# Gated cross-attention and gated normalised linear layer with low-rank weight update

A Trainium2 kernel in raw Bass, and a series of changes to it. Each change is traced through the code, then its result is given.

The kernel walks `T` = 64 tiles of 128 rows, four batches of 16. For each tile the tensor engine multiplies the transposed `xT` by `wc`, which holds the gated weight and the centred context columns, so one pass gives both the linear product and the attention scores. The vector and scalar engines turn the scores into a softmax, and its transposed probabilities multiply `stacks` to add the context to the row and to its product; the pool engine forms the low parts of `xT`, the inverse deviations `rs` and most of `x1_bias`. Products live in a ring of three `y_ps` pairs of PSUM banks beside `a_ps` and `c_ps`. Each engine has its own program, and counted semaphores such as `xl_ready`, `s_ready`, `pT_hi`, `pT_lo` and `out_ready` order them, with a specially arranged tail for the last three tiles.

## The inputs

The reference program's inputs, by name, type and shape:

~~~text
x: float32 [4, 2048, 512]
ctx_1024: float32 [4, 77, 512]
g_xattn: float32 [1]
g_ffn: float32 [1]
L0_ffn_W: float32 [512, 512]
L0_ffn_b: float32 [512]
L0_ffn_lora_down: float32 [4, 100]
L0_ffn_lora_up: float32 [50, 4]
L0_ffn_down_aux: float32 [100, 512]
L0_ffn_up_aux: float32 [512, 50]
~~~

## The kernel

This version passes the check below.

~~~python
from contextlib import ExitStack
import concourse.bass as bass
from concourse import mybir
F32 = mybir.dt.float32
F32R = mybir.dt.float32r
ALU = mybir.AluOpType
ACT = mybir.ActivationFunctionType
AX = mybir.AxisListType
P = 128
EPS = 1e-5
XRING = 8
UNIT = 2
ORING = 4
TRING = 4
YRING = 3
def build_kernel(nc, x, xt_in, ctx_in, W, b, low_in, low_out, out):
    B, S, D = x.shape
    V = ctx_in.shape[1]
    LR = low_in.shape[1] - D
    U = low_out.shape[0]
    LQ = 32
    KC = D // P
    TB = S // P
    T = B * TB
    HB = XRING
    STATS, ROWS, CENTRE, TURN, PRODUCT, TAKE, SWITCH = HB, HB + 1, HB + 2, HB + 3, HB + 4, HB + 5, 2 * HB - 1
    H = D // 2
    VP = V + 1
    Q = P // 2
    R = VP - Q
    K0 = 96 + R
    DMAS = 5
    FIRST = DMAS + 1
    TAIL = 48
    PACK = (VP, V + TAIL, 2 * V - TAIL)
    BY = 16
    assert TB == 2 * HB and VP + R <= 96 and D == 512 and B == 4 and TAIL % BY == 0 and V <= PACK[2] <= PACK[1] <= P
    x_units = x.rearrange("b (u p n) d -> (b u) p n d", p=P, n=UNIT)
    out_units = out.rearrange("b (u p n) d -> (b u) p n d", p=P, n=UNIT)
    with ExitStack() as stack:
        def sb(name, shape, dt=F32):
            return stack.enter_context(nc.sbuf_tensor(name, shape, dt))
        def ps(name, shape, dt=F32):
            return stack.enter_context(nc.psum_tensor(name, shape, dt))
        def sem(name):
            return stack.enter_context(nc.semaphore(name))
        ident = sb("ident", [P, P])
        wc = sb("wc", [P, KC, 2, D + VP], F32R)
        xT = sb("xT", [P, TRING, 2, KC, P], F32R)
        low_in_sb = sb("low_in_sb", [low_in.shape[0], LR + D])
        low_out_sb = sb("low_out_sb", [U, LR + D])
        v_hi = sb("v_hi", [P, 2 * D], F32R)
        v_lo = sb("v_lo", [P, 2 * D], F32R)
        stacks = sb("stacks", [P, 2, 2, 2 * D], F32R)
        ct = sb("ct", [P, 2, 2, KC, P], F32R)
        w_all = sb("w_all", [P, 2 + KC * D])
        up_st = sb("up_st", [LR, D], F32R)
        dn_st = sb("dn_st", [LR, D], F32R)
        c_rows = sb("c_rows", [P, D])
        c_cent = sb("c_cent", [P, D])
        b_row = sb("b_row", [P, D])
        pT = sb("pT", [P, 2, 2, P], F32R)
        p_ext = sb("p_ext", [P, 2, 1 + 2 * V])
        tg = sb("tg", [P, 2])
        tg_row = sb("tg_row", [P, 1])
        half_neg = sb("half_neg", [P, 2])
        eps = sb("eps", [P, 2])
        c_bn = sb("c_bn", [P, 6])
        c_mv = sb("c_mv", [P, 2])
        bn = sb("bn", [P, 2, 6])
        stat = sb("stat", [P, 4, 3])
        stat_eps = sb("stat_eps", [P, 4, 2])
        rs = sb("rs", [P, 4, 2])
        s_max = sb("s_max", [P, 2])
        neg_max = sb("neg_max", [P, 2])
        e_sum = sb("e_sum", [P, 2])
        e_inv = sb("e_inv", [P, 2])
        x1_sum = sb("x1_sum", [P, 2])
        x1_nmean = sb("x1_nmean", [P, 2])
        expd = sb("expd", [P, 2, Q + V - 1])
        bias_g = sb("bias_g", [P, D])
        x1 = sb("x1", [P, 2, D])
        x1_bias = sb("x1_bias", [P, 4, D])
        o_sb = sb("o_sb", [P, ORING, D])
        squares = sb("squares", [P, 2, D])
        x_sb = sb("x_sb", [P, XRING, D])
        xt_raw = sb("xt_raw", [P, XRING // UNIT, UNIT, KC, P])
        w_part = w_all[:, 2:2 + KC * D].rearrange("p (c o i) -> p c o i", c=KC, o=KC)
        y_ps = ps("y_ps", [P, YRING, 2, D])
        a_ps = ps("a_ps", [P, D])
        c_ps = ps("c_ps", [P, D])
        ct_all = c_ps[:, :].rearrange("p (c v) -> p c v", c=KC)
        def ct_ps(n):
            return ct_all[:, :, 0:PACK[n]]
        def ct_part(n, part):
            return ct[:, n % 2, part, :, 0:PACK[n]]
        def y_half(k, h):
            if k == T - 1 and h == 1:
                return c_ps[:, :]
            return y_ps[:, k % YRING, h, :]
        def spare():
            return y_ps[:, (T - 1) % YRING, 1, :]
        def a_bank(k):
            return spare() if k == T - 1 else a_ps[:, :]
        def y_both(k):
            return y_ps[:, k % YRING, :, 0:H]
        def scores(k):
            return y_half(k, 1)[:, H:H + V]
        def p_transposed(k):
            if k == T - 1:
                return c_ps[:, H + VP:H + VP + P]
            if k == T - 2:
                return spare()[:, 0:P]
            return y_half(k, 0)[:, H:H + P]
        def twice(k):
            e = expd[:, k % 2, 0:1]
            return bass.AP(tensor=e.tensor, offset=e.offset, ap=[e.ap[0], [Q - 1, 2], [1, V]])
        def cw_ps(n):
            return a_ps[0:VP, :] if n == 0 else c_ps[0:PACK[n], :]
        def up_bank():
            return y_ps[0:LR, 0, 0, :]
        def w_bank(c):
            return y_ps[:, 1 + c // 2, c % 2, :]
        ld_x = [sem(f"ld_x{i}") for i in range(XRING // UNIT)]
        st_o = [sem(f"st_o{i}") for i in range(ORING // UNIT)]
        ld_w = [sem(f"ld_w{i}") for i in range(KC)]
        ld_b, ld_in, ld_out, ld_ctx = (sem(n) for n in ("ld_b", "ld_in", "ld_out", "ld_ctx"))
        zeroed, ident_ok, tg_ok, biasg_ok = (sem(n) for n in ("zeroed", "ident_ok", "tg_ok", "biasg_ok"))
        low_mm, dn_hi_ok, dn_ok, up_hi_ok, up_ok = (
            sem(n) for n in ("low_mm", "dn_hi_ok", "dn_ok", "up_hi_ok", "up_ok"))
        w_tr, w_hi_ok, w_lo_ok = (sem(n) for n in ("w_tr", "w_hi_ok", "w_lo_ok"))
        ld_first_xt, row0_ok, row_gate, row_gate_ok = (sem(n) for n in ("ld_first_xt", "row0_ok", "row_gate", "row_gate_ok"))
        c_own, c_centred, c_tr, ct_hi_ok, ct_lo_ok = (sem(n) for n in ("c_own", "c_centred", "c_tr", "ct_hi_ok", "ct_lo_ok"))
        c_cols, cw_mm, v_hi_ok, v_lo_ok = (sem(n) for n in ("c_cols", "cw_mm", "v_hi_ok", "v_lo_ok"))
        stacked = [sem(f"stacked{i}") for i in range(2)]
        ld_xt = [sem(f"ld_xt{i}") for i in range(XRING // UNIT)]
        xh_ready, xl_ready, x_done = (sem(n) for n in ("xh_ready", "xl_ready", "x_done"))
        bn_ok, mv_ready, rs_own, rs_ready = (sem(n) for n in ("bn_ok", "mv_ready", "rs_own", "rs_ready"))
        max_own, nmax_ready, exp_done, inv_ready, p_ready = (
            sem(n) for n in ("max_own", "nmax_ready", "exp_done", "inv_ready", "p_ready"))
        expd_ok, x0_hi, first_hi, first_lo = (sem(n) for n in ("expd_ok", "x0_hi", "first_hi", "first_lo"))
        s_ready, pt_ready, pT_hi, pT_lo, a_ready, y_ready = (
            sem(n) for n in ("s_ready", "pt_ready", "pT_hi", "pT_lo", "a_ready", "y_ready"))
        last_x1b_ready, last_mean = (sem(n) for n in ("last_x1b_ready", "last_mean"))
        x1_ready, nmean_ready, var1_ready, x1b_ready, out_ready = (
            sem(n) for n in ("x1_ready", "nmean_ready", "var1_ready", "x1b_ready", "out_ready"))
        def all_tiles(step, prep, until=T + 1):
            for t in range(until):
                step(t, t)
                if t % TB >= HB and t < T - 2 * TB:
                    prep(t // TB + 1, t % TB)
        def switches(t, k):
            return t % TB == k and t < T - TB
        def packs(t, k):
            return t % TB == k and t < T - 2 * TB
        def columns_done(n):
            return 2 * n + 2 + (2 if n >= 2 else 0)
        def real(t):
            return 0 <= t < T
        def first(t, n):
            return t < n
        def x_landed(eng, t, k):
            eng.wait_ge(ld_x[k % XRING // UNIT], 16 * (unit_turn(t, k, XRING) + 1))
        def xt_landed(eng, t, k):
            if t == 0:
                eng.wait_ge(ld_first_xt, 16)
            else:
                eng.wait_ge(ld_xt[k % XRING // UNIT], 16 * (unit_turn(t, k, XRING) + 1))
        def stack_landed(n):
            return 16 * (FIRST, DMAS + 2, FIRST + 3 + DMAS + 1, 2 * DMAS + 2)[n]
        def unit_turn(t, k, ring):
            return t // ring
        block = stack.enter_context(nc.Block())
        def load_w(eng, c):
            at, end = 2 + c * D if c else 0, 2 + (c + 1) * D
            eng.dma_start(w_all[:, at:end], W[:, at:end]).then_inc(ld_w[c], 16)
        @block.sync
        def _(sp):
            def load_x(u, slot):
                sp.dma_start(x_sb[:, UNIT * slot:UNIT * slot + UNIT, :],
                             x_units[u:u + 1].rearrange("o p n d -> p (o n) d")).then_inc(ld_x[slot], 16)
            def load_xt(u, slot):
                sp.dma_start(xt_raw[:, slot:slot + 1, :, :, :].rearrange("p o n c r -> p (o n c r)"),
                             xt_in[u:u + 1].rearrange("o p e -> p (o e)")).then_inc(ld_xt[slot], 16)
            def load_ctx(n):
                at = V + (n - 1) * PACK[1]
                cut = PACK[n] // BY * BY
                for a, z in ((0, cut), (cut, PACK[n])):
                    sp.dma_start(c_rows[a:z, :], ctx_in.rearrange("b v d -> (b v) d")[at + a:at + z, :])\
                        .then_inc(ld_ctx, 16)
            def copy(n, rows, s, source, at, cols):
                sp.dma_start(stacks[rows, n % 2, s, cols].bitcast(F32),
                             source[at:at + rows.stop - rows.start, cols].bitcast(F32)).then_inc(stacked[n % 2], 16)
            def stack_hi(n, at, cols):
                lead = 1 if n else 0
                copy(n, slice(lead, VP), 0, v_hi, at, cols)
                copy(n, slice(96, K0), 0, v_hi, at + Q - lead, cols)
                copy(n, slice(lead, Q), 1, v_hi, at, cols)
            def stack_lo(n, at, cols):
                lead = 1 if n else 0
                copy(n, slice(VP, VP + R), 0, v_lo, at + Q - lead, cols)
                copy(n, slice(Q + lead, P), 1, v_lo, at, cols)
            def stack_row0():
                sp.wait_ge(first_hi, 2)
                sp.wait_ge(first_lo, 1)
                sp.wait_ge(stacked[0], stack_landed(0))
                for at, part in ((0, slice(0, 2)), (Q, slice(1, 2))):
                    sp.dma_start(stacks[at:at + 1, 1, part, :].bitcast(F32), stacks[at:at + 1, 0, part, :].bitcast(F32))\
                        .then_inc(stacked[1], 16)
            def stack_head(n):
                both = slice(0, 2 * D)
                copy(n, slice(1, 1 + TAIL), 0, v_hi, V, both)
                copy(n, slice(1, 1 + TAIL), 1, v_hi, V, both)
                copy(n, slice(Q + 1, Q + 1 + TAIL), 1, v_lo, V, both)
            def stack_rest(n):
                both = slice(0, 2 * D)
                rest = Q - 1 - TAIL
                copy(n, slice(1 + TAIL, Q), 0, v_hi, 0, both)
                copy(n, slice(Q, VP), 0, v_hi, rest, both)
                copy(n, slice(96, K0), 0, v_hi, rest, both)
                copy(n, slice(1 + TAIL, Q), 1, v_hi, 0, both)
                copy(n, slice(VP, VP + R), 0, v_lo, rest, both)
                copy(n, slice(Q + 1 + TAIL, P), 1, v_lo, 0, both)
            def first_stack_lo():
                sp.wait_ge(v_lo_ok, 2)
                sp.dma_start(stacks[VP:VP + R, 0, 0, D:2 * D].bitcast(F32), v_lo[Q:VP, D:2 * D].bitcast(F32))\
                    .then_inc(stacked[0], 16)
            def rows_cast(n):
                sp.wait_ge(v_hi_ok, 2 * n + 1)
                sp.wait_ge(v_lo_ok, 2 * n + 2)
            def unit(u):
                o, i, later = u % (ORING // UNIT), u % (XRING // UNIT), u + XRING // UNIT
                sp.wait_ge(out_ready, UNIT * u + UNIT)
                sp.dma_start(out_units[u].rearrange("p n d -> p (n d)"),
                             o_sb[:, UNIT * o:UNIT * o + UNIT, :].rearrange("p n d -> p (n d)")).then_inc(st_o[o], 16)
                if later < T // UNIT:
                    load_x(later, i)
                    sp.wait_ge(xl_ready, UNIT * u + UNIT)
                    load_xt(later, i)
            def load_x0t(n, done):
                sp.dma_start(xt_raw[:, 0, n, :, :].rearrange("p c r -> p (c r)"),
                             xt_in[0, :, n * D:n * D + D]).then_inc(done, 16)
            sp.dma_start(low_in_sb[:, :], low_in).then_inc(ld_in, 16)
            load_w(sp, 0)
            load_w(sp, 2)
            load_w(sp, 3)
            load_x(0, 0)
            load_x0t(1, ld_xt[0])
            load_xt(1, 1)
            load_x(1, 1)
            sp.dma_start(b_row[:, 0:D], b.partition_broadcast(P)).then_inc(ld_b, 16)
            sp.wait_ge(zeroed, 1)
            sp.wait_ge(v_hi_ok, 1)
            stack_hi(0, 0, slice(0, D))
            sp.wait_ge(v_lo_ok, 1)
            stack_lo(0, 0, slice(0, D))
            first_stack_lo()
            for u in range(2, XRING // UNIT):
                load_xt(u, u)
                load_x(u, u)
            NU = TB // UNIT
            for u in range(B * NU - 1):
                n, k = u // NU, u % NU
                if n < 2 and k == 1:
                    sp.wait_ge(v_lo_ok, 2 * n + 2)
                    load_ctx(n + 1)
                if n == 0 and k == 0:
                    stack_row0()
                if n == 0 and k == NU - 2:
                    rows_cast(1)
                    stack_hi(1, 0, slice(0, 2 * D))
                    stack_lo(1, 0, slice(0, 2 * D))
                if n == 1 and k == 1:
                    sp.wait_ge(y_ready, TB)
                    stack_head(2)
                if n == 1 and k == NU - 2:
                    rows_cast(2)
                    stack_rest(2)
                if n == 2 and k == 1:
                    sp.wait_ge(y_ready, 2 * TB)
                    stack_hi(3, V - TAIL, slice(0, 2 * D))
                    stack_lo(3, V - TAIL, slice(0, 2 * D))
                unit(u)
            sp.wait_ge(out_ready, T - 1)
            sp.dma_start(out_units[T // UNIT - 1][:, 0, :], o_sb[:, (T - 2) % ORING, :]).then_inc(st_o[-1], 16)
            for h in range(2):
                sp.wait_ge(out_ready, T + h)
                sp.dma_start(out_units[T // UNIT - 1][:, 1, h * H:(h + 1) * H],
                             o_sb[:, (T - 1) % ORING, h * H:(h + 1) * H]).then_inc(st_o[-1], 16)
            for i, s in enumerate(st_o):
                sp.wait_ge(s, 16 * (T // ORING) + (32 if i == len(st_o) - 1 else 0))
        @block.gpsimd
        def _(pool):
            pool.memset(ident[:, :], 0.0).then_inc(ident_ok, 1)
            pool.memset(half_neg[:, :], -0.5).then_inc(ident_ok, 1)
            pool.memset(eps[:, :], EPS).then_inc(ident_ok, 1)
            pool.wait_ge(ident_ok, 3)
            pool.affine_select(out=ident[:, :], in_=ident[:, :], compare_op=ALU.not_equal, fill=1.0,
                               base=0, pattern=[[-1, P]], channel_multiplier=1).then_inc(ident_ok, 1)
            pool.memset(c_rows[0:1, :], 0.0).then_inc(row0_ok, 1)
            pool.memset(stacks[:, :, 0, :].bitcast(F32), 0.0).then_inc(zeroed, 1)
            pool.memset(wc[:, :, :, D + V:D + VP].bitcast(F32), 0.0).then_inc(zeroed, 1)
            def x_lo(t, k):
                if t == 0:
                    pool.wait_ge(x0_hi, 1)
                else:
                    pool.wait_ge(xh_ready, t)
                pool.tensor_tensor(xT[:, k % TRING, 1, :, :], xt_raw[:, k % XRING // UNIT, k % UNIT, :, :],
                                   xT[:, k % TRING, 0, :, :].bitcast(F32), ALU.subtract).then_inc(xl_ready, 1)
            def step(t, k):
                if t == T - 3:
                    x_lo(t + 2, k + 2)
                if real(t - 1) and real(t):
                    j, q = (k - 1) % 2, (k - 1) % 4
                    if first(t - 1, 1):
                        pool.wait_ge(biasg_ok, 1)
                    pool.wait_ge(x1_ready, t)
                    if not first(t, 5):
                        pool.wait_ge(out_ready, t - 4)
                    pool.tensor_tensor(x1_bias[:, q, :], x1[:, j, :], bias_g[:, :], ALU.add).then_inc(x1b_ready, 1)
                if not real(t):
                    if real(t + 2):
                        x_lo(t + 2, k + 2)
                q, a, b = (k + 2) % 4, 0 if real(t + 2) else 1, 2 if real(t - 1) else 1
                if real(t - 1):
                    pool.wait_ge(var1_ready, t)
                if real(t + 2):
                    pool.wait_ge(mv_ready, t + 3)
                pool.tensor_tensor(stat_eps[:, q, a:b], stat[:, q, 1 + a:1 + b], eps[:, a:b], ALU.add).then_inc(rs_own, 1)
                pool.wait_ge(rs_own, t + 3)
                pool.tensor_tensor(rs[:, q, a:b], stat_eps[:, q, a:b], half_neg[:, a:b], ALU.pow).then_inc(rs_ready, 1)
                if real(t) and t < T - 3:
                    x_lo(t + 2, k + 2)
            def prep(n, k):
                pass
            xt_landed(pool, 0, 0)
            pool.tensor_copy(xT[:, 0, 0, :, :], xt_raw[:, 0, 0, :, :]).then_inc(x0_hi, 1)
            for k in (-2, -1):
                step(k, k)
            pool.wait_ge(ld_b, 16)
            pool.tensor_scalar(bias_g[:, :], b_row[:, 0:D], tg[:, 1:2], None, ALU.mult).then_inc(biasg_ok, 1)
            all_tiles(step, prep)
        @block.scalar
        def _(act):
            act.dma_start(c_rows[1:VP, :], ctx_in[0]).then_inc(ld_ctx, 16)
            act.dma_start(low_out_sb[:, :], low_out).then_inc(ld_out, 16)
            load_w(act, 1)
            act.dma_start(xt_raw[:, 0, 0, :, :].rearrange("p c r -> p (c r)"), xt_in[0, :, 0:D]).then_inc(ld_first_xt, 16)
            def ctx_rows_hi(n):
                act.wait_ge(ld_ctx, 32 * n + 16)
                if n == 0:
                    act.wait_ge(row0_ok, 1)
                    act.wait_ge(tg_ok, 1)
                else:
                    act.wait_ge(stacked[(n - 1) % 2], stack_landed(n - 1))
                if n == 2:
                    act.wait_ge(stacked[0], 16 * (FIRST + 3))
                act.activation(v_hi[0:PACK[n], 0:D], c_rows[0:PACK[n], :], ACT.Copy, scale=tg[0:PACK[n], 0:1]).then_inc(v_hi_ok, 1)
            def ctx_product_hi(n):
                act.wait_ge(cw_mm, n + 1)
                act.activation(v_hi[0:PACK[n], D:2 * D], cw_ps(n), ACT.Copy, scale=tg[0:PACK[n], 0:1]).then_inc(v_hi_ok, 1)
            def prep(n, k):
                if k == TURN:
                    act.wait_ge(c_tr, n + 1)
                    act.activation(ct_part(n, 0), ct_ps(n), ACT.Copy).then_inc(ct_hi_ok, 1)
            def ctx_columns(n):
                act.wait_ge(s_ready, TB * n)
                act.wait_ge(ct_lo_ok, min(n, 2) + 1)
                for part in range(2):
                    if n == 2:
                        act.activation(wc[:, :, part, D:D + TAIL], ct[:, 1, part, :, V:V + TAIL].bitcast(F32), ACT.Copy)\
                            .then_inc(c_cols, 1)
                        act.activation(wc[:, :, part, D + TAIL:D + V], ct[:, 0, part, :, 0:V - TAIL].bitcast(F32), ACT.Copy)\
                            .then_inc(c_cols, 1)
                    else:
                        at = 0 if n == 1 else V - TAIL
                        act.activation(wc[:, :, part, D:D + V], ct[:, n % 2 if n == 1 else 0, part, :, at:at + V].bitcast(F32),
                                       ACT.Copy).then_inc(c_cols, 1)
            def x_hi(t, k):
                xt_landed(act, t, k)
                if not first(t, TRING):
                    act.wait_ge(x_done, t - TRING + 1)
                act.activation(xT[:, k % TRING, 0, :, :], xt_raw[:, k % XRING // UNIT, k % UNIT, :, :], ACT.Copy)\
                    .then_inc(xh_ready, 1)
            def p_hi(t, k):
                act.wait_ge(pt_ready, t + 1)
                act.activation(pT[0:96, k % 2, 0, :], p_transposed(k)[0:96, :], ACT.Copy).then_inc(pT_hi, 1)
                act.activation(pT[Q:P, k % 2, 1, :], p_transposed(k)[0:Q, :], ACT.Copy).then_inc(pT_hi, 1)
            def exponents(t, k):
                j = k % 2
                act.wait_ge(nmax_ready, t + 1)
                if first(t, 1):
                    act.wait_ge(expd_ok, 1)
                act.activation(expd[:, j, 0:V], scores(k), ACT.Exp, bias=neg_max[:, j:j + 1],
                               scale=rs[:, k % 4, 0:1], accum_out=e_sum[:, j:j + 1]).then_inc(exp_done, 1)
            def probabilities(t, k):
                j = k % 2
                act.wait_ge(inv_ready, t + 1)
                act.activation(p_ext[:, j, 1:1 + 2 * V].rearrange("p (a v) -> p a v", a=2), twice(k), ACT.Copy,
                               scale=e_inv[:, j:j + 1]).then_inc(p_ready, 1)
            def variance(t, k):
                s = (k + 3) % 4
                act.wait_ge(nmean_ready, t + 1)
                act.activation(squares[:, k % 2, :], x1[:, k % 2, :], ACT.Square, bias=x1_nmean[:, k % 2:k % 2 + 1],
                               scale=D ** -0.5, accum_out=stat[:, s, 2:3]).then_inc(var1_ready, 1)
            def first_product_hi():
                act.wait_ge(cw_mm, 1)
                act.wait_ge(zeroed, 1)
                act.wait_ge(row_gate_ok, 1)
                act.activation(stacks[0:VP, 0, 0, D:2 * D], cw_ps(0), ACT.Copy, scale=tg_row[0:VP, 0:1]).then_inc(first_hi, 1)
            def first_product_copies():
                act.wait_ge(first_hi, 1)
                act.activation(stacks[0:Q, 0, 1, D:2 * D], stacks[0:Q, 0, 0, D:2 * D].bitcast(F32), ACT.Copy)\
                    .then_inc(first_hi, 1)
                act.activation(stacks[96:K0, 0, 0, D:2 * D], stacks[Q:VP, 0, 0, D:2 * D].bitcast(F32), ACT.Copy)\
                    .then_inc(first_hi, 1)
            def step(t, k):
                if real(t - 1):
                    p_hi(t - 1, k - 1)
                if t == T - 3:
                    x_hi(t + 2, k + 2)
                if switches(t, SWITCH):
                    ctx_columns(t // TB + 1)
                exponents(t, k)
                if t == 0:
                    first_product_hi()
                probabilities(t, k)
                if t == 0:
                    first_product_copies()
                if t < T - 3:
                    x_hi(t + 2, k + 2)
                if real(t - 1):
                    variance(t - 1, k - 1)
                if packs(t, STATS):
                    ctx_rows_hi(t // TB + 1)
                if packs(t, TAKE):
                    ctx_product_hi(t // TB + 1)
            def last_tiles():
                p_hi(T - 3, T - 3)
                exponents(T - 2, T - 2)
                probabilities(T - 2, T - 2)
                exponents(T - 1, T - 1)
                p_hi(T - 2, T - 2)
                probabilities(T - 1, T - 1)
                variance(T - 3, T - 3)
                p_hi(T - 1, T - 1)
                variance(T - 2, T - 2)
                variance(T - 1, T - 1)
            act.wait_ge(low_mm, 1)
            act.activation(dn_st[:, :], a_ps[0:LR, :], ACT.Copy).then_inc(dn_hi_ok, 1)
            act.wait_ge(low_mm, 2)
            act.activation(up_st[:, :], up_bank(), ACT.Copy).then_inc(up_hi_ok, 1)
            prep(0, TURN)
            act.wait_ge(ct_hi_ok, 1)
            act.activation(wc[:, :, 0, D:D + V], ct_part(0, 0)[:, :, 1:VP].bitcast(F32), ACT.Copy).then_inc(c_cols, 1)
            act.wait_ge(ld_w[0], 16)
            act.activation(tg[:, :], w_all[:, 0:2], ACT.Tanh).then_inc(tg_ok, 1)
            act.wait_ge(tg_ok, 1)
            act.activation(tg_row[:, :], tg[:, 0:1], ACT.Copy).then_inc(row_gate, 1)
            for c in range(KC):
                act.wait_ge(w_tr, c + 1)
                act.activation(wc[:, c, 0, 0:D], w_bank(c), ACT.Copy, scale=tg[:, 1:2]).then_inc(w_hi_ok, 1)
            ctx_rows_hi(0)
            x_hi(1, 1)
            all_tiles(step, prep, T - 2)
            last_tiles()
        @block.tensor
        def _(pe):
            def stay_busy(count):
                for _ in range(count):
                    pe.matmul(y_ps[:, 0, 1, 0:P], ident[:, :], ident[:, :], start=True, stop=True)
            pe.wait_ge(ident_ok, 4)
            stay_busy(8)
            pe.wait_ge(ld_in, 16)
            pe.matmul(a_ps[0:LR, :], low_in_sb[:, 0:LR], low_in_sb[:, LR:LR + D], start=True, stop=True)\
                .then_inc(low_mm, 1)
            def prep(n, k):
                if k == TURN:
                    pe.wait_ge(c_centred, n + 1)
                    if n:
                        pe.wait_ge(v_lo_ok, 2 * n)
                    for c in range(KC):
                        mm = pe.transpose(ct_ps(n)[:, c, :], c_cent[0:PACK[n], c * P:(c + 1) * P], ident[0:PACK[n], 0:PACK[n]])
                    mm.then_inc(c_tr, 1)
                if k == PRODUCT:
                    pe.wait_ge(ct_hi_ok, n + 1)
                    pe.wait_ge(ct_lo_ok, n + 1)
                    m = 0
                    for c in range(KC):
                        for lhs, rhs in ((0, 0), (0, 1), (1, 0)):
                            mm = pe.matmul(cw_ps(n), ct_part(n, lhs)[:, c, :], wc[:, c, rhs, 0:D],
                                           start=(m == 0), stop=(m == 3 * KC - 1))
                            m += 1
                    mm.then_inc(cw_mm, 1)
            def x_product(t, k, h, chunks):
                n = H if h == 0 else H + VP
                for c in chunks:
                    for part, w in ((0, 0), (0, 1), (1, 0)):
                        mm = pe.matmul(y_half(k, h)[:, 0:n], xT[:, k % TRING, part, c, :], wc[:, c, w, h * H:h * H + n],
                                       start=(c == 0 and part == 0 and w == 0),
                                       stop=(c == KC - 1 and part == 1), skip_group_check=True)
                if chunks[-1] == KC - 1:
                    mm.then_inc(s_ready if h == 1 else x_done, 1)
            def cw_part(c, lhs, rhs):
                return pe.matmul(cw_ps(0), ct_part(0, lhs)[:, c, :], wc[:, c, rhs, 0:D], start=(c == 0 and lhs == 0 and rhs == 0),
                                 stop=(c == KC - 1 and rhs == 1), skip_group_check=True)
            def first_scores():
                pe.wait_ge(xl_ready, 1)
                pe.wait_ge(c_cols, 2)
                pe.wait_ge(ct_lo_ok, 1)
                for c in range(KC):
                    pe.wait_ge(w_hi_ok, c + 1)
                    for part in range(2):
                        pe.matmul(y_half(0, 1)[:, 0:H + VP], xT[:, 0, part, c, :], wc[:, c, 0, H:H + H + VP],
                                  start=(c == 0 and part == 0), stop=False, skip_group_check=True)
                        cw_part(c, part, 0)
                    pe.wait_ge(w_lo_ok, c + 1)
                    mm = pe.matmul(y_half(0, 1)[:, 0:H + VP], xT[:, 0, 0, c, :], wc[:, c, 1, H:H + H + VP],
                                   start=False, stop=(c == KC - 1), skip_group_check=True)
                mm.then_inc(s_ready, 1)
                for c in range(KC):
                    mm = cw_part(c, 0, 1)
                mm.then_inc(cw_mm, 1)
            def p_transpose(t, k):
                if t == T - 1:
                    pe.wait_ge(last_mean, 1)
                pe.wait_ge(p_ready, min(2 * t + 2, 2 * T - 1))
                pe.matmul(p_transposed(k)[0:96, :], p_ext[:, k % 2, 0:96], ident[:, :],
                          is_transpose=True, start=(t == T - 2), stop=True, skip_group_check=True).then_inc(pt_ready, 1)
            def p_rows(t, k):
                pe.wait_ge(pT_hi, 2 * t + 2)
                pe.wait_ge(pT_lo, 2 * t + 2)
                pair = t // TB % 2
                if k % TB == 0:
                    pe.wait_ge(stacked[pair], stack_landed(t // TB))
                    if t == 0:
                        pe.wait_ge(first_hi, 3)
                        pe.wait_ge(first_lo, 1)
                if not first(t, 1) and t < T - 1:
                    pe.wait_ge(x1_ready, t)
                rows = (K0, P)
                for s in range(2):
                    mm = pe.matmul(a_bank(k), pT[0:rows[s], k % 2, s, :], stacks[0:rows[s], pair, s, 0:D],
                                   start=(s == 0), stop=(s == 1))
                mm.then_inc(a_ready, 1)
            def p_products(t, k):
                pair = t // TB % 2
                rows = (K0, P)
                for h in (1, 0):
                    for s in range(2):
                        mm = pe.matmul(y_half(k, h)[:, 0:H], pT[0:rows[s], k % 2, s, :],
                                       stacks[0:rows[s], pair, s, D + h * H:D + (h + 1) * H],
                                       start=False, stop=(s == 1), skip_group_check=True)
                mm.then_inc(y_ready, 1)
            def step(t, k):
                if t == 0:
                    first_scores()
                else:
                    pe.wait_ge(xl_ready, t + 1)
                    if not first(t, YRING):
                        pe.wait_ge(out_ready, t - YRING + 1)
                    if k % TB == 0:
                        pe.wait_ge(c_cols, columns_done(t // TB))
                    x_product(t, k, 1, range(0, 1))
                if real(t - 1):
                    p_transpose(t - 1, k - 1)
                if t:
                    x_product(t, k, 1, range(1, KC))
                x_product(t, k, 0, range(0, KC // 2))
                if real(t - 1):
                    p_rows(t - 1, k - 1)
                    p_products(t - 1, k - 1)
                x_product(t, k, 0, range(KC // 2, KC))
            def last_three():
                z, a, b = T - 3, T - 2, T - 1
                pe.wait_ge(xl_ready, a + 1)
                pe.wait_ge(out_ready, a - YRING + 1)
                x_product(a, a, 1, range(0, 1))
                p_transpose(z, z)
                x_product(a, a, 1, range(1, KC))
                pe.wait_ge(xl_ready, b + 1)
                pe.wait_ge(v_hi_ok, 5)
                pe.wait_ge(v_lo_ok, 6)
                x_product(b, b, 1, range(0, KC))
                p_rows(z, z)
                pe.wait_ge(out_ready, b - YRING + 1)
                p_transpose(a, a)
                p_products(z, z)
                x_product(a, a, 0, range(0, KC - 1))
                p_rows(a, a)
                p_transpose(b, b)
                x_product(a, a, 0, range(KC - 1, KC))
                p_products(a, a)
                x_product(b, b, 0, range(0, 1))
                p_rows(b, b)
                x_product(b, b, 0, range(1, KC))
                p_products(b, b)
            def w_transposes(c):
                pe.wait_ge(ld_w[c], 16)
                for o in range(KC):
                    pe.matmul(w_bank(c)[:, o * P:(o + 1) * P], w_part[:, c, o, :], ident[:, :],
                              is_transpose=True, start=(o == 0), stop=False, skip_group_check=True)
            def low_rank(c):
                pe.matmul(w_bank(c), dn_st[:, c * P:(c + 1) * P], up_st[:, :], start=False, stop=True,
                          skip_group_check=True).then_inc(w_tr, 1)
            pe.wait_ge(ld_out, 16)
            pe.matmul(up_bank(), low_out_sb[:, 0:LR], low_out_sb[:, LR:LR + D], start=True, stop=True)\
                .then_inc(low_mm, 1)
            prep(0, TURN)
            w_transposes(0)
            pe.wait_ge(dn_ok, 1)
            pe.wait_ge(up_ok, 1)
            low_rank(0)
            for c in range(1, KC):
                w_transposes(c)
                low_rank(c)
            all_tiles(step, prep, T - 2)
            last_three()
        @block.vector
        def _(dve):
            dve.memset(expd[:, :, :], 0.0).then_inc(expd_ok, 1)
            def ctx_rows_lo(n):
                dve.wait_ge(c_own, 2 * n + 1)
                dve.wait_ge(v_hi_ok, 2 * n if n else 1)
                m = PACK[n]
                dve.scalar_tensor_tensor(out=v_lo[0:m, 0:D], in0=c_rows[0:m, :], scalar=tg[0:m, 0:1],
                                         in1=v_hi[0:m, 0:D].bitcast(F32), op0=ALU.mult, op1=ALU.subtract)\
                    .then_inc(v_lo_ok, 1)
            def ctx_mean(n):
                dve.bn_aggr(c_mv[0:PACK[n], :], c_bn[0:PACK[n], :]).then_inc(c_own, 1)
            def prep(n, k):
                if k == STATS:
                    dve.wait_ge(ld_ctx, 32 * n + 16)
                    if n == 0:
                        dve.wait_ge(row0_ok, 1)
                    dve.bn_stats(c_bn[0:PACK[n], :], c_rows[0:PACK[n], :]).then_inc(c_own, 1)
                if k == ROWS:
                    ctx_rows_lo(n)
                    ctx_mean(n)
                if k == CENTRE:
                    dve.wait_ge(c_own, 2 * n + 2)
                    if n == 0:
                        dve.wait_ge(ident_ok, 4)
                        dve.tensor_scalar(c_cent[0:VP, :], c_rows[0:VP, :], c_mv[0:VP, 0:1], ident[0:VP, 0:1],
                                          ALU.subtract, ALU.add).then_inc(c_centred, 1)
                    else:
                        dve.tensor_scalar(c_cent[0:PACK[n], :], c_rows[0:PACK[n], :], c_mv[0:PACK[n], 0:1], None, ALU.subtract)\
                            .then_inc(c_centred, 1)
                if k == TURN:
                    dve.wait_ge(ct_hi_ok, n + 1)
                    dve.tensor_tensor(ct_part(n, 1), ct_ps(n), ct_part(n, 0).bitcast(F32), ALU.subtract)\
                        .then_inc(ct_lo_ok, 1)
                if k == TAKE:
                    dve.wait_ge(v_hi_ok, 2 * n + 1)
                    m = PACK[n]
                    dve.scalar_tensor_tensor(out=v_lo[0:m, D:2 * D], in0=cw_ps(n), scalar=tg[0:m, 0:1],
                                             in1=v_hi[0:m, D:2 * D].bitcast(F32), op0=ALU.mult, op1=ALU.subtract)\
                        .then_inc(v_lo_ok, 1)
            def row_stats(t, k):
                x_landed(dve, t, k)
                dve.bn_stats(bn[:, k % 2, :], x_sb[:, k % XRING, :]).then_inc(bn_ok, 1)
                dve.wait_ge(bn_ok, t + 1)
                dve.bn_aggr(stat[:, k % 4, 0:2], bn[:, k % 2, :]).then_inc(mv_ready, 1)
            def maxima(t, k):
                j = k % 2
                dve.wait_ge(s_ready, t + 1)
                dve.reduce_max(s_max[:, j:j + 1], scores(k), AX.X).then_inc(max_own, 1)
                dve.wait_ge(max_own, t + 1)
                dve.wait_ge(rs_ready, t + 1)
                dve.tensor_scalar(neg_max[:, j:j + 1], s_max[:, j:j + 1], rs[:, k % 4, 0:1], -1.0,
                                  ALU.mult, ALU.mult).then_inc(nmax_ready, 1)
                if not first(t, 2):
                    dve.wait_ge(pt_ready, t - 1)
                dve.tensor_scalar(p_ext[:, j, 0:1], stat[:, k % 4, 0:1], -1.0, None, ALU.mult)\
                    .then_inc(last_mean if t == T - 1 else p_ready, 1)
            def x1_rows(t, k):
                j = k % 2
                dve.wait_ge(a_ready, t + 1)
                if not first(t, 2):
                    dve.wait_ge(var1_ready, t - 1)
                    dve.wait_ge(x1b_ready, t - 1)
                dve.scalar_tensor_tensor(out=x1[:, j, :], in0=a_bank(k), scalar=1.0, in1=x_sb[:, k % XRING, :],
                                         op0=ALU.mult, op1=ALU.add, accum_out=x1_sum[:, j:j + 1])\
                    .then_inc(x1_ready, 1)
            def x1_mean(t, k):
                j = k % 2
                dve.wait_ge(x1_ready, t + 1)
                dve.tensor_scalar(x1_nmean[:, j:j + 1], x1_sum[:, j:j + 1], -D ** -1.5, None, ALU.mult)\
                    .then_inc(nmean_ready, 1)
            def inverse(t, k):
                j = k % 2
                dve.wait_ge(exp_done, t + 1)
                dve.reciprocal(e_inv[:, j:j + 1], e_sum[:, j:j + 1]).then_inc(inv_ready, 1)
            def p_lo(t, k):
                j, r = k % 2, p_transposed(k)
                dve.wait_ge(pT_hi, 2 * t + 1)
                dve.tensor_tensor(pT[96:K0, j, 0, :], r[Q:VP, :], pT[Q:VP, j, 0, :].bitcast(F32), ALU.subtract)\
                    .then_inc(pT_lo, 1)
                dve.wait_ge(pT_hi, 2 * t + 2)
                dve.tensor_tensor(pT[0:Q, j, 1, :], r[0:Q, :], pT[0:Q, j, 0, :].bitcast(F32), ALU.subtract)\
                    .then_inc(pT_lo, 1)
            def output(t, k):
                q = k % 4
                dve.wait_ge(y_ready, t + 1)
                dve.wait_ge(rs_ready, t + 4)
                if t == T - 1:
                    dve.wait_ge(last_x1b_ready, 1)
                else:
                    dve.wait_ge(x1b_ready, t + 1)
                if not first(t, ORING):
                    dve.wait_ge(st_o[q // UNIT], 16 * unit_turn(t, k, ORING))
                if t == T - 1:
                    for h in range(2):
                        cols = slice(h * H, (h + 1) * H)
                        dve.scalar_tensor_tensor(out=o_sb[:, q, cols], in0=y_half(k, h)[:, 0:H], scalar=rs[:, (k + 3) % 4, 1:2],
                                                 in1=x1_bias[:, q, cols], op0=ALU.mult, op1=ALU.add).then_inc(out_ready, 1)
                else:
                    dve.scalar_tensor_tensor(out=o_sb[:, q, :].rearrange("p (h d) -> p h d", h=2), in0=y_both(k),
                                             scalar=rs[:, (k + 3) % 4, 1:2],
                                             in1=x1_bias[:, q, :].rearrange("p (h d) -> p h d", h=2),
                                             op0=ALU.mult, op1=ALU.add).then_inc(out_ready, 1)
            def first_product_lo():
                dve.wait_ge(first_hi, 1)
                dve.scalar_tensor_tensor(out=v_lo[Q:VP, D:2 * D], in0=cw_ps(0)[Q:VP, :], scalar=tg_row[Q:VP, 0:1],
                                         in1=stacks[Q:VP, 0, 0, D:2 * D].bitcast(F32), op0=ALU.mult, op1=ALU.subtract)\
                    .then_inc(v_lo_ok, 1)
                dve.scalar_tensor_tensor(out=stacks[Q:P, 0, 1, D:2 * D], in0=cw_ps(0)[0:Q, :], scalar=tg_row[0:Q, 0:1],
                                         in1=stacks[0:Q, 0, 0, D:2 * D].bitcast(F32), op0=ALU.mult, op1=ALU.subtract)\
                    .then_inc(first_lo, 1)
            def step(t, k):
                maxima(t, k)
                if t == 0:
                    row_stats(1, 1)
                if real(t - 2):
                    output(t - 2, k - 2)
                inverse(t, k)
                if t == 0:
                    first_product_lo()
                if real(t - 1):
                    x1_rows(t - 1, k - 1)
                    x1_mean(t - 1, k - 1)
                row_stats(t + 2, k + 2)
                p_lo(t, k)
            def last_x1_bias():
                dve.wait_ge(biasg_ok, 1)
                dve.tensor_tensor(x1_bias[:, (T - 1) % 4, :], x1[:, (T - 1) % 2, :], bias_g[:, :], ALU.add).then_inc(last_x1b_ready, 1)
            def last_tiles():
                maxima(T - 2, T - 2)
                output(T - 4, T - 4)
                inverse(T - 2, T - 2)
                maxima(T - 1, T - 1)
                x1_rows(T - 3, T - 3)
                inverse(T - 1, T - 1)
                x1_mean(T - 3, T - 3)
                p_lo(T - 2, T - 2)
                x1_rows(T - 2, T - 2)
                p_lo(T - 1, T - 1)
                x1_mean(T - 2, T - 2)
                output(T - 3, T - 3)
                x1_rows(T - 1, T - 1)
                x1_mean(T - 1, T - 1)
                output(T - 2, T - 2)
                dve.wait_ge(x1_ready, T)
                last_x1_bias()
                output(T - 1, T - 1)
            prep(0, STATS)
            dve.wait_ge(c_own, 1)
            ctx_mean(0)
            prep(0, CENTRE)
            dve.wait_ge(dn_hi_ok, 1)
            dve.tensor_tensor(dn_st[2 * LQ:LR, :], a_ps[2 * LQ:LR, :], dn_st[2 * LQ:LR, :].bitcast(F32), ALU.subtract)\
                .then_inc(dn_ok, 1)
            dve.wait_ge(up_hi_ok, 1)
            dve.tensor_tensor(up_st[LQ:2 * LQ, :], up_bank()[LQ:2 * LQ, :], up_st[LQ:2 * LQ, :].bitcast(F32),
                              ALU.subtract).then_inc(up_ok, 1)
            prep(0, TURN)
            dve.tensor_tensor(wc[:, :, 1, D:D + V], ct_ps(0)[:, :, 1:VP], ct_part(0, 0)[:, :, 1:VP].bitcast(F32), ALU.subtract)\
                .then_inc(c_cols, 1)
            dve.wait_ge(row_gate, 1)
            dve.memset(tg_row[0:1, :], 1.0).then_inc(row_gate_ok, 1)
            for c in range(KC):
                dve.wait_ge(w_hi_ok, c + 1)
                dve.scalar_tensor_tensor(out=wc[:, c, 1, 0:D], in0=w_bank(c), scalar=tg[:, 1:2],
                                         in1=wc[:, c, 0, 0:D].bitcast(F32), op0=ALU.mult, op1=ALU.subtract)\
                    .then_inc(w_lo_ok, 1)
                if c == 2:
                    row_stats(0, 0)
            ctx_rows_lo(0)
            all_tiles(step, prep, T - 2)
            last_tiles()
def kernel(x, ctx_1024, g_xattn, g_ffn, L0_ffn_W, L0_ffn_b, L0_ffn_lora_down, L0_ffn_lora_up,
           L0_ffn_down_aux, L0_ffn_up_aux):
    import numpy as np
    import concourse.bacc as bacc
    from concourse.bass_utils import run_bass_kernel_spmd
    nc = bacc.Bacc("TRN2", target_bir_lowering=False, num_devices=1)
    def thrice(a):
        wide = np.zeros((a.shape[0], 64 + a.shape[1]), a.dtype)
        for q in range(3):
            wide[:, 32 * q:32 * q + a.shape[1]] = a
        return wide
    b, n, d = x.shape
    xt = np.reshape(x, (b * n // (UNIT * 128), 128, UNIT, d // 128, 128))
    xt = np.reshape(np.transpose(xt, (0, 4, 2, 3, 1)), (b * n // (UNIT * 128), 128, UNIT * d))
    gates = np.broadcast_to(np.concatenate([g_xattn, g_ffn]), (128, 2))
    rows = np.reshape(L0_ffn_W, (d // 128, 128, d // 128, 128))
    rows = np.reshape(np.transpose(rows, (1, 2, 0, 3)), (128, d * d // 128))
    ins = {
        "x": x, "xt": xt, "ctx": ctx_1024, "w": np.concatenate([gates, rows], axis=1),
        "b": L0_ffn_b,
        "low_in": np.concatenate([thrice(np.transpose(L0_ffn_lora_down)), L0_ffn_down_aux], axis=1),
        "low_out": np.concatenate([thrice(L0_ffn_lora_up), np.transpose(L0_ffn_up_aux)], axis=1),
    }
    arrays, args = {}, []
    for name, a in ins.items():
        arrays[f"in_{name}"] = np.ascontiguousarray(a)
        args.append(nc.dram_tensor(f"in_{name}", arrays[f"in_{name}"].shape, mybir.dt.from_np(arrays[f"in_{name}"].dtype),
                                   kind="ExternalInput").ap())
    out = nc.dram_tensor("out", x.shape, F32, kind="ExternalOutput").ap()
    build_kernel(nc, *args, out)
    r = run_bass_kernel_spmd(nc, [arrays], core_ids=[0])
    return r.results[0]["out"]
~~~

## The check

Each version is built for the chip and then run in the instruction-level simulator with its race detector on. The run must end, and the outputs must be finite and agree with the reference within bounds. A version can fail by a data race (a PSUM bank conflict among them), a semaphore race, a deadlock, NaN or inf, wrong values, a read of memory that it has not written, or a refusal by the build. The simulator fills memory that was never written with NaN and refuses most reads of bytes that still belong to an earlier tile.

## Change 1, to the kernel above

~~~diff
--- before.py
+++ after.py
@@ -504,19 +504,24 @@
             def cw_part(c, lhs, rhs):
                 return pe.matmul(cw_ps(0), ct_part(0, lhs)[:, c, :], wc[:, c, rhs, 0:D], start=(c == 0 and lhs == 0 and rhs == 0),
                                  stop=(c == KC - 1 and rhs == 1), skip_group_check=True)
+            def score_part(c, part, w):
+                return pe.matmul(y_half(0, 1)[:, 0:H + VP], xT[:, 0, part, c, :], wc[:, c, w, H:H + H + VP],
+                                 start=(c == 0 and part == 0 and w == 0), stop=(c == KC - 1 and part == 1), skip_group_check=True)
             def first_scores():
-                pe.wait_ge(xl_ready, 1)
+                pe.wait_ge(x0_hi, 1)
                 pe.wait_ge(c_cols, 2)
                 pe.wait_ge(ct_lo_ok, 1)
                 for c in range(KC):
                     pe.wait_ge(w_hi_ok, c + 1)
-                    for part in range(2):
-                        pe.matmul(y_half(0, 1)[:, 0:H + VP], xT[:, 0, part, c, :], wc[:, c, 0, H:H + H + VP],
-                                  start=(c == 0 and part == 0), stop=False, skip_group_check=True)
-                        cw_part(c, part, 0)
+                    score_part(c, 0, 0)
+                    cw_part(c, 0, 0)
+                    cw_part(c, 1, 0)
+                for c in range(KC):
                     pe.wait_ge(w_lo_ok, c + 1)
-                    mm = pe.matmul(y_half(0, 1)[:, 0:H + VP], xT[:, 0, 0, c, :], wc[:, c, 1, H:H + H + VP],
-                                   start=False, stop=(c == KC - 1), skip_group_check=True)
+                    score_part(c, 0, 1)
+                pe.wait_ge(xl_ready, 1)
+                for c in range(KC):
+                    mm = score_part(c, 1, 0)
                 mm.then_inc(s_ready, 1)
                 for c in range(KC):
                     mm = cw_part(c, 0, 1)
@@ -608,12 +613,15 @@
                 .then_inc(low_mm, 1)
             prep(0, TURN)
             w_transposes(0)
+            w_transposes(2)
             pe.wait_ge(dn_ok, 1)
             pe.wait_ge(up_ok, 1)
             low_rank(0)
-            for c in range(1, KC):
-                w_transposes(c)
-                low_rank(c)
+            w_transposes(1)
+            low_rank(1)
+            low_rank(2)
+            w_transposes(3)
+            low_rank(3)
             all_tiles(step, prep, T - 2)
             last_three()
         @block.vector
@@ -759,9 +767,9 @@
                 output(T - 3, T - 3)
                 x1_rows(T - 1, T - 1)
                 x1_mean(T - 1, T - 1)
-                output(T - 2, T - 2)
                 dve.wait_ge(x1_ready, T)
                 last_x1_bias()
+                output(T - 2, T - 2)
                 output(T - 1, T - 1)
             prep(0, STATS)
             dve.wait_ge(c_own, 1)
~~~

The change splits `first_scores` into passes gated by `x0_hi`, `w_lo_ok` and `xl_ready`, moves `w_transposes(2)` ahead of `low_rank(0)`, and puts `last_x1_bias` before `output(T - 2)`. Two things are to be checked: whether every operand `score_part` reads, including column `D + V` of `wc`, is written before its matmul, and whether `w_bank(2)` keeps its transposes intact until `low_rank(2)` adds to them.

The scalar copies write `wc` part 0 below column `D` (`w_hi_ok`), the vector subtraction writes part 1 (`w_lo_ok`); both are awaited to `c + 1`. Columns `D` to `D + V - 1` raise `c_cols` once per part, awaited to 2. `xT` part 0 needs `x0_hi` 1 and part 1 `xl_ready` 1. Column `D + V` is zeroed by a pool memset queued before the `tensor_copy` that raises `x0_hi`. In the Trainium skill's "GPSIMD Engine Reference" each core starts an instruction after finishing its share of the previous one, and completion needs all eight cores, so `x0_hi` covers that memset too.

`w_bank(2)` is `y_ps[:, 2, 0, :]`, one whole bank, opened by its `o == 0` transpose. Until `low_rank(2)` the tensor engine writes only `y_ps[:, 1, 0, :]` and `y_ps[:, 1, 1, :]`. The Trainium skill's "PSUM — Partial Sum Buffer" confines a start to its own bank, so `low_rank(2)` adds to intact transposes, and `w_tr` still counts chunks 0 to 3 in order.

`last_x1_bias` needs `x1_ready` 64 from `x1_rows(T - 1, T - 1)`, queued before it, and nothing from `output(T - 2, T - 2)`.

Verdict: it passes the check.

Result: the version passed the check.

## Change 2, to the kernel above

~~~diff
--- before.py
+++ after.py
@@ -329,7 +329,7 @@
                 pool.tensor_tensor(stat_eps[:, q, a:b], stat[:, q, 1 + a:1 + b], eps[:, a:b], ALU.add).then_inc(rs_own, 1)
                 pool.wait_ge(rs_own, t + 3)
                 pool.tensor_tensor(rs[:, q, a:b], stat_eps[:, q, a:b], half_neg[:, a:b], ALU.pow).then_inc(rs_ready, 1)
-                if real(t) and t < T - 3:
+                if real(t) and real(t + 2):
                     x_lo(t + 2, k + 2)
             def prep(n, k):
                 pass
@@ -417,19 +417,21 @@
             def step(t, k):
                 if real(t - 1):
                     p_hi(t - 1, k - 1)
-                if t == T - 3:
-                    x_hi(t + 2, k + 2)
+                if t == T:
+                    variance(t - 2, k - 2)
                 if switches(t, SWITCH):
                     ctx_columns(t // TB + 1)
-                exponents(t, k)
+                if real(t):
+                    exponents(t, k)
                 if t == 0:
                     first_product_hi()
-                probabilities(t, k)
+                if real(t):
+                    probabilities(t, k)
                 if t == 0:
                     first_product_copies()
-                if t < T - 3:
+                if real(t + 2):
                     x_hi(t + 2, k + 2)
-                if real(t - 1):
+                if real(t - 1) and t != T - 1:
                     variance(t - 1, k - 1)
                 if packs(t, STATS):
                     ctx_rows_hi(t // TB + 1)
~~~

The change lets the closing `x_lo` of the pool `step` run whenever `real(t)` and `real(t + 2)` hold, and gives the scalar `step` `real` guards, a later `x_hi` for tile `T - 1` and a `variance` branch. Two things are to be checked: whether no `x_lo` writes `xT` after `xl_ready` releases its readers, and whether the moved `x_hi` and the pool's `x_lo` at `T - 3` cannot block each other.

With `T` 64, the pool `step` still opens with `if t == T - 3:` and calls `x_lo` for tile 63 at `t` 61. The new closing guard, `real(t) and real(t + 2)`, also holds at 61, so tile 63 is subtracted twice. The first call raises `xl_ready` to 64, which `last_three` awaits before `x_product(b, b, 1, range(0, KC))`; those matmuls read `xT` slot 3, part 1. The second call writes that slot and part again. It waits for `xh_ready` 63, and the pool waits between the calls are `x1_ready` 61, `out_ready` 57, `var1_ready` 61, `mv_ready` 64 and its own `rs_own` 64. None follows the tile-63 matmuls, so write and read race. Both calls compute the same difference from unchanged inputs, so a chip would store equal bytes; the check's ordering rule is what breaks.

The first call awaits `x_hi` of tile 63, now behind `probabilities` of tile 61. That needs `maxima`, `output` of tile 59 and `inverse`, whose largest pool demands, `rs_ready` 63 and `x1b_ready` 60, come from pool step 60. No circle forms, and the race is reached.

Verdict: it fails with a data race.

Result: the version failed with a data race.

~~~text
RaceCondition: Single-core race (core 0)
WRITE(xT) without proper synchronization with prior op READ(xT) which is PE instruction #2009, but this WRITE is only synchronized with PE instructions through #1983.
Prior Instruction I-4172 :  PE Matmult out=[dt.float32@c_ps_set:[[512, 128], [1, 334]]] in=[dt.float32r@wc_set+256:[[4720, 128], [1, 334]], dt.float32r@xT_set+3584:[[4096, 128], [1, 128]]] start_tensor_calc=False stop_tensor_calc=False tile_size=(128, 128) tile_position=(0, 0) 
Current Instruction I-907 :  PL TensorTensor wait:S[xh_ready]>=63 out=[dt.float32r@xT_set+3584:[[4096, 128], [1, 512]]] in=[dt.float32@xt_raw_set+3584:[[4096, 128], [1, 512]], dt.float32@xT_set+3072:[[4096, 128], [1, 512]]] op=AluOpType.subtract  update:S[xl_ready]++1
~~~

## Change 3, on top of change 1

~~~diff
--- before.py
+++ after.py
@@ -439,8 +439,8 @@
                 p_hi(T - 3, T - 3)
                 exponents(T - 2, T - 2)
                 probabilities(T - 2, T - 2)
+                p_hi(T - 2, T - 2)
                 exponents(T - 1, T - 1)
-                p_hi(T - 2, T - 2)
                 probabilities(T - 1, T - 1)
                 variance(T - 3, T - 3)
                 p_hi(T - 1, T - 1)
@@ -575,7 +575,8 @@
                 if real(t - 1):
                     p_rows(t - 1, k - 1)
                     p_products(t - 1, k - 1)
-                x_product(t, k, 0, range(KC // 2, KC))
+                if t < T - 3:
+                    x_product(t, k, 0, range(KC // 2, KC))
             def last_three():
                 z, a, b = T - 3, T - 2, T - 1
                 pe.wait_ge(xl_ready, a + 1)
@@ -587,18 +588,19 @@
                 pe.wait_ge(v_hi_ok, 5)
                 pe.wait_ge(v_lo_ok, 6)
                 x_product(b, b, 1, range(0, KC))
-                p_rows(z, z)
+                x_product(z, z, 0, range(KC // 2, KC))
                 pe.wait_ge(out_ready, b - YRING + 1)
                 p_transpose(a, a)
+                p_rows(z, z)
                 p_products(z, z)
-                x_product(a, a, 0, range(0, KC - 1))
+                x_product(a, a, 0, range(0, 1))
                 p_rows(a, a)
+                x_product(a, a, 0, range(1, 2))
                 p_transpose(b, b)
-                x_product(a, a, 0, range(KC - 1, KC))
+                x_product(a, a, 0, range(2, KC))
                 p_products(a, a)
-                x_product(b, b, 0, range(0, 1))
                 p_rows(b, b)
-                x_product(b, b, 0, range(1, KC))
+                x_product(b, b, 0, range(0, KC))
                 p_products(b, b)
             def w_transposes(c):
                 pe.wait_ge(ld_w[c], 16)
@@ -748,19 +750,21 @@
                     x1_rows(t - 1, k - 1)
                     x1_mean(t - 1, k - 1)
                 row_stats(t + 2, k + 2)
-                p_lo(t, k)
+                if t < T - 3:
+                    p_lo(t, k)
             def last_x1_bias():
                 dve.wait_ge(biasg_ok, 1)
                 dve.tensor_tensor(x1_bias[:, (T - 1) % 4, :], x1[:, (T - 1) % 2, :], bias_g[:, :], ALU.add).then_inc(last_x1b_ready, 1)
             def last_tiles():
                 maxima(T - 2, T - 2)
+                p_lo(T - 3, T - 3)
+                inverse(T - 2, T - 2)
                 output(T - 4, T - 4)
-                inverse(T - 2, T - 2)
                 maxima(T - 1, T - 1)
+                p_lo(T - 2, T - 2)
+                inverse(T - 1, T - 1)
                 x1_rows(T - 3, T - 3)
-                inverse(T - 1, T - 1)
                 x1_mean(T - 3, T - 3)
-                p_lo(T - 2, T - 2)
                 x1_rows(T - 2, T - 2)
                 p_lo(T - 1, T - 1)
                 x1_mean(T - 2, T - 2)
~~~

The change defers the last two chunks of tile `T - 3`'s half-0 `x_product` into `last_three` and reorders the final `p_rows`, `p_hi`, `p_lo` and `inverse` calls. Two things are to be checked: whether the deferred `x_product` writes `y_half(z, 0)` only when `p_hi` and `p_lo` are not reading that bank, and whether the reordered waits of `last_three` and both `last_tiles` can all be met.

With `T` 64, `z` is 61 and `p_transposed(z)` is `y_half(z, 0)[:, H:H + P]`, in the bank whose columns 0 to 255 the deferred `x_product(z, z, 0, range(KC // 2, KC))` writes. `p_transpose(z, z)` raises `pt_ready` to 62, which releases `p_hi(T - 3, T - 3)` to read partitions 0 to 95, then 0 to 63. Between that transpose and the deferred matmuls the tensor engine awaits only `xl_ready` 64, `v_hi_ok` 5 and `v_lo_ok` 6. The first rests on `x_hi` of tile 63, ahead of that `p_hi` on the scalar queue; the others belong to earlier context work. The `pT_hi` 124 wait sits in `p_rows(z, z)`, now later. The chunk-2 matmul and the second scalar read are unordered, a collision under the Trainium skill's "PSUM — Partial Sum Buffer" even for disjoint columns. `p_lo(T - 3, T - 3)` is equally unguarded, but its first subtraction awaits `pT_hi` 123, so a scalar read comes first.

The waits can be met: `p_transpose(a, a)` needs `output(T - 4, T - 4)` and `inverse(T - 2, T - 2)`, both ahead of `p_lo(T - 2, T - 2)`, and precedes `p_rows(z, z)`. The fault is the collision.

Verdict: it fails with a data race.

Result: the version failed with a data race.

~~~text
PsumBankConflict: PSUM bank conflict (core 0): PE WRITE(y_ps) and the earlier Activation READ(y_ps) both use PSUM bank 2, partitions 0-31, and nothing orders them: the earlier instruction is Activation instruction #404 and engine PE is only synchronized with Activation instructions through #401. Two engines may not access one 2048-byte PSUM bank within the same 32-partition quadrant at the same time, reads included and whether or not their bytes overlap (here partitions 0-63 on Activation and 0-127 on PE): the bank is one single-ported RAM per partition and the hardware does not arbitrate. On trn2 the NEFF runs to completion and NRT reports TRAINIUM_NC_ERROR_TYPE_PSUM_COLLISION (NRT_EXEC_COMPLETED_WITH_ERR, code 1004), a colliding read can return corrupted data and a colliding Activation or DVE write is mostly dropped; measured for every pairing of a PE write, an Activation read or write and a DVE read or write in one block, clean across quadrants and across banks. Order the two with a semaphore wait, or put them on different banks. (neuron-cc's scheduler fences such pairs, in a pass concourse does not run; Tile serializes the accesses to each PSUM bank.)
[cut]
~~~

## Change 4, on top of change 1

~~~diff
--- before.py
+++ after.py
@@ -439,8 +439,8 @@
                 p_hi(T - 3, T - 3)
                 exponents(T - 2, T - 2)
                 probabilities(T - 2, T - 2)
+                p_hi(T - 2, T - 2)
                 exponents(T - 1, T - 1)
-                p_hi(T - 2, T - 2)
                 probabilities(T - 1, T - 1)
                 variance(T - 3, T - 3)
                 p_hi(T - 1, T - 1)
@@ -575,7 +575,8 @@
                 if real(t - 1):
                     p_rows(t - 1, k - 1)
                     p_products(t - 1, k - 1)
-                x_product(t, k, 0, range(KC // 2, KC))
+                if t < T - 3:
+                    x_product(t, k, 0, range(KC // 2, KC))
             def last_three():
                 z, a, b = T - 3, T - 2, T - 1
                 pe.wait_ge(xl_ready, a + 1)
@@ -587,18 +588,21 @@
                 pe.wait_ge(v_hi_ok, 5)
                 pe.wait_ge(v_lo_ok, 6)
                 x_product(b, b, 1, range(0, KC))
-                p_rows(z, z)
+                pe.wait_ge(pT_hi, 2 * z + 2)
+                pe.wait_ge(pT_lo, 2 * z + 2)
+                x_product(z, z, 0, range(KC // 2, KC))
                 pe.wait_ge(out_ready, b - YRING + 1)
                 p_transpose(a, a)
+                p_rows(z, z)
                 p_products(z, z)
-                x_product(a, a, 0, range(0, KC - 1))
+                x_product(a, a, 0, range(0, 1))
                 p_rows(a, a)
+                x_product(a, a, 0, range(1, 2))
                 p_transpose(b, b)
-                x_product(a, a, 0, range(KC - 1, KC))
+                x_product(a, a, 0, range(2, KC))
                 p_products(a, a)
-                x_product(b, b, 0, range(0, 1))
                 p_rows(b, b)
-                x_product(b, b, 0, range(1, KC))
+                x_product(b, b, 0, range(0, KC))
                 p_products(b, b)
             def w_transposes(c):
                 pe.wait_ge(ld_w[c], 16)
@@ -748,19 +752,21 @@
                     x1_rows(t - 1, k - 1)
                     x1_mean(t - 1, k - 1)
                 row_stats(t + 2, k + 2)
-                p_lo(t, k)
+                if t < T - 3:
+                    p_lo(t, k)
             def last_x1_bias():
                 dve.wait_ge(biasg_ok, 1)
                 dve.tensor_tensor(x1_bias[:, (T - 1) % 4, :], x1[:, (T - 1) % 2, :], bias_g[:, :], ALU.add).then_inc(last_x1b_ready, 1)
             def last_tiles():
                 maxima(T - 2, T - 2)
+                p_lo(T - 3, T - 3)
+                inverse(T - 2, T - 2)
                 output(T - 4, T - 4)
-                inverse(T - 2, T - 2)
                 maxima(T - 1, T - 1)
+                p_lo(T - 2, T - 2)
+                inverse(T - 1, T - 1)
                 x1_rows(T - 3, T - 3)
-                inverse(T - 1, T - 1)
                 x1_mean(T - 3, T - 3)
-                p_lo(T - 2, T - 2)
                 x1_rows(T - 2, T - 2)
                 p_lo(T - 1, T - 1)
                 x1_mean(T - 2, T - 2)
~~~

The change defers part of tile `T - 3`'s `x_product` into `last_three` behind waits on `pT_hi` and `pT_lo`, and reorders the final `p_hi`, `p_lo`, `inverse` and `p_rows` calls. Two things are to be checked: whether those waits cover every read of `p_transposed(z)` in the bank being written, and whether `p_lo(T - 3)`, placed after `maxima(T - 2)`, can always run to release them.

For `z` = 61, `y_half(z, 0)` is the bank `y_ps[:, 1, 0, :]`. Its transposed part is read by two activations in `p_hi`, each raising `pT_hi`, and two subtractions in `p_lo`, each raising `pT_lo`. Two increments per tile make 124 after tile 61, and both new waits ask for `2 * z + 2`, which is 124. The bank's previous reader, `output` of tile 58, was awaited through `out_ready` 59 in step 61. The deferred chunks carry `start=False` and touch columns 0 to 255 only. Every read is covered.

`p_lo(T - 3, T - 3)` stands behind `maxima(T - 2, T - 2)`, which needs `s_ready` 63, `rs_ready` 63 and `pt_ready` 61. The tensor queue issues the tile-62 half-1 product before the new waits, and pool step 60 gives `rs_ready` 63. `p_hi(T - 3, T - 3)` needs `pt_ready` 62 from `p_transpose(z, z)`, also ahead of them. So `p_lo` runs.

Afterwards `p_transpose(a, a)` needs `inverse(T - 2, T - 2)` and `output(T - 4, T - 4)`, both before `p_lo(T - 2, T - 2)`; `p_hi(T - 2, T - 2)` then has `pt_ready` 63 without `exponents(T - 1, T - 1)`.

Verdict: it passes the check.

Result: the version passed the check.
